# A change to a kernel

A Trainium2 kernel in raw Bass. Each change is traced through the code before it is run; then its result is given, and at the end why.

## The inputs

From the reference program:

~~~python
kernel_name = 'mk_gps_d2_gnn_r16_280b8b'
~~~

The reference program's inputs, by name, type and shape:

~~~text
x: float32 [3125, 256]
src: int32 [50000]
dst: int32 [50000]
edge_type_8: int32 [50000]
L0_gnn_W: float32 [8, 256, 256]
L0_gnn_attn_src: float32 [8, 32]
L0_gnn_attn_dst: float32 [8, 32]
L0_mix_W_qkv: float32 [256, 384]
L0_mix_W_out: float32 [128, 256]
L0_mix_b_out: float32 [256]
L0_ffn_Wr: float32 [256, 8]
L0_ffn_W1s: float32 [256, 1024]
L0_ffn_b1s: float32 [1024]
L0_ffn_W2s: float32 [1024, 256]
L0_ffn_b2s: float32 [256]
L0_ffn_W1p: float32 [8, 256, 1024]
L0_ffn_b1p: float32 [8, 1024]
L0_ffn_W2p: float32 [8, 1024, 256]
L0_ffn_b2p: float32 [8, 256]
L1_gnn_W1: float32 [256, 256]
L1_gnn_b1: float32 [256]
L1_gnn_W2: float32 [256, 256]
L1_gnn_att_src: float32 [256]
L1_gnn_att_dst: float32 [256]
L1_gnn_b2: float32 [256]
L1_mix_w_qkv: float32 [256, 768]
L1_mix_b_qkv: float32 [768]
L1_mix_norm_g: float32 [256]
L1_mix_norm_b: float32 [256]
L1_mix_w_fc1: float32 [256, 768]
L1_mix_b_fc1: float32 [768]
L1_mix_w_fc2: float32 [768, 256]
L1_mix_b_fc2: float32 [256]
L1_ffn_attention_mask: float32 [8, 1, 1, 256]
L1_ffn_wr: float32 [256, 1]
L1_ffn_br: float32 [1]
L1_ffn_w1: float32 [256, 1024]
L1_ffn_b1: float32 [1024]
L1_ffn_w2: float32 [1024, 256]
L1_ffn_b2: float32 [256]
~~~

## The kernel

This version passes the check below. Parts that the changes do not touch are left out, as marked.

~~~python
import itertools
from contextlib import ExitStack, contextmanager
import concourse.bass as bass
from concourse import mybir
ALU = mybir.AluOpType
ACT = mybir.ActivationFunctionType
AX = mybir.AxisListType
F32 = mybir.dt.float32
I32 = mybir.dt.int32
U32 = mybir.dt.uint32
P = 128
N = 3125
D = 256
DC = D // P
NT = (N + P - 1) // P
NP = NT * P
TAIL = N - (NT - 1) * P
U = 5
assert NT % U == 0
CREDIT = 5
# ... lines 21 to 24 left out
def before(u, slots, unroll=U):
    d = 1
    while ((u - d) % unroll) % slots != u % slots:
        d += 1
    return d
def earlier(i, u, slots, unroll=U):
    mine = [v for v in range(unroll) if v % slots == u % slots]
    return i * len(mine) + mine.index(u)
@contextmanager
def stage(nc, *names):
    here = next(STAGES)
    sems = [nc.alloc_semaphore(f"{n}_{here}") for n in names]
    with nc.Block() as block:
        yield (block, *sems)
    nc.clear_and_free_semaphores(sems)
    nc.all_engine_barrier()
class Mem:
    def __init__(self, nc):
        self.nc, self.ctx = nc, ExitStack()
    def __enter__(self):
        return self
    def __exit__(self, *a):
        return self.ctx.__exit__(*a)
    def sb(self, name, shape, dt=F32):
        return self.ctx.enter_context(self.nc.sbuf_tensor(name, shape, dt))
    def ps(self, name, shape, dt=F32):
        return self.ctx.enter_context(self.nc.psum_tensor(name, shape, dt))
def constants(nc, c, x, x_in):
    with Mem(nc) as m, stage(nc, "x_zeroed", "x_loaded", "iotas", "chain") as (block, x_zeroed, x_loaded, iotas, chain):
        part = c.part
        @block.gpsimd
        def _(pool):
            pool.iota(c.iota[:], [[1, P]], 0, 0, allow_small_or_imprecise_dtypes=True)
            pool.iota(part[:], [[0, 1]], 0, 1, allow_small_or_imprecise_dtypes=True)
            pool.iota(c.head[:], [[P, DC], [-D0, H0]], 0, 1, allow_small_or_imprecise_dtypes=True)
            pool.iota(c.token[:], [[P, NT]], 0, 1, allow_small_or_imprecise_dtypes=True).then_inc(iotas, 1)
        @block.sync
        def _(sp):
            full = (NT - 1) * P
            sp.dma_start(x[:, 0:NT - 1, :], x_in[0:full].rearrange("(t p) d -> p t d", p=P)).then_inc(x_loaded, 16)
            sp.wait_ge(x_zeroed, 1)
            sp.dma_start(x[0:TAIL, NT - 1, :], x_in[full:N]).then_inc(x_loaded, 16)
            sp.wait_ge(x_loaded, 32)
# ... lines 68 to 81 left out
        self.part = m.sb("part", [P, 1])
        self.iota = m.sb("iota", [P, P])
# ... lines 84 to 86 left out
        self.token = m.sb("token", [P, NT])
        self.valid = m.sb("valid", [P, NT])
        self.mask = m.sb("mask", [P, NT])
        self.ones = m.sb("ones", [P, P])
        self.ident = m.sb("ident", [P, P])
def layer_norm(nc, tag, c, x, xnt, xn=None, gain=None, bias=None):
    with Mem(nc) as m, stage(nc, *(tag + n for n in (
# ... lines 94 to 99 left out
        turn = m.ps(tag + "turn", [P, U, 512])
# ... lines 101 to 178 left out
def weights0(nc, c, a, cat):
    with Mem(nc) as m, stage(nc, "w_loaded", "av_loaded", "kv_loaded", "blocked", "turned", "kept", "scored") as (
# ... lines 181 to 184 left out
        turn = m.ps("turn0", [P, 2, 512])
        score = m.ps("score0", [P, DC, R0, 2 * H0])
        @block.sync
        def _(sp):
            sp.dma_start(w[:], a["L0_gnn_W"].rearrange("r o f -> (r o) f").rearrange("(q p) f -> p q f", p=P)).then_inc(w_loaded, 16)
            for s, n in enumerate(("attn_src", "attn_dst")):
                sp.dma_start(av[:, s, :], a["L0_gnn_" + n].rearrange("h d -> (h d)").rearrange("(k p) -> p k", p=P),
                             allow_slow_non_contiguous=True).then_inc(av_loaded, 16)
            sp.dma_start(cat[:, :, CK:COLS0], a["L0_mix_W_qkv"].rearrange("(k p) j -> p k j", p=P)[:, :, P:3 * P]).then_inc(kv_loaded, 16)
            sp.wait_ge(kv_loaded, 16)
# ... lines 195 to 225 left out
        def _(act):
            for r in range(R0):
                act.wait_ge(turned, r + 1)
                act.copy(cat[:, :, r * D:(r + 1) * D], turn[:, r % 2, :].rearrange("p (k o) -> p k o", k=DC)).then_inc(kept, 1)
def project0(nc, c, xnt, cat, values, source_scores, target, keys, vals):
    nb = len(CHUNKS0)
    with Mem(nc) as m, stage(nc, "staged", "used", "multiplied", "by_act", "by_dve", "stored0", "stored1", "zeroed") as (
            block, staged, used, multiplied, by_act, by_dve, stored0, stored1, zeroed):
        stored = (stored0, stored1)
# ... lines 235 to 241 left out
        def _(pool):
            with pool.Fori(0, NT // U) as i:
                for u in range(U):
                    t = i * U + u
                    pool.wait_ge(used, t - before(u, 2) + 1 + CREDIT)
                    pool.tensor_copy(slot[:, u % 2], xnt[:, :, bass.ts(t, P)]).then_inc(staged, 1)
# ... lines 248 to 303 left out
def linear_attention0(nc, c, a, keys, vals, g):
    scale = 32 ** -0.5
    with Mem(nc) as m, stage(nc, "loaded", "dve_did", "pe_did", "act_did", "exped") as (
# ... lines 307 to 314 left out
        inv = m.sb("inv0", [P, P])
# ... lines 316 to 318 left out
        turn = m.ps("mt0", [P, 512])
        rows = m.ps("mr0", [P, 512])
# ... lines 321 to 325 left out
        def _(sp):
            sp.dma_start(wq[:], a["L0_mix_W_qkv"].rearrange("(k p) j -> p k j", p=P)[:, :, 0:P]).then_inc(loaded, 16)
            sp.dma_start(wo[:], a["L0_mix_W_out"]).then_inc(loaded, 16)
# ... lines 329 to 351 left out
        def _(act):
            act.wait_ge(pe_did, 3)
            act.copy(wqt[:], turn[:, P:P + DC * P].rearrange("p (k f) -> p k f", k=DC)).then_inc(act_did, 1)
            act.wait_ge(dve_did, 5)
            act.activation(keys[:], keys[:], ACT.Exp).then_inc(exped, 1)
# ... lines 357 to 383 left out
        def _(pool):
            with pool.Fori(0, NT // U) as i:
                for u in range(U):
                    t = i * U + u
                    pool.wait_ge(multiplied, t - before(u, 2) + 1 + CREDIT)
                    pool.tensor_copy(slot[:, u % 2], xnt[:, :, bass.ts(t, P)]).then_inc(staged, 1)
# ... lines 390 to 401 left out
        def _(dve):
            dve.sem_inc(added, CREDIT)
            with dve.Fori(0, NT // U) as i:
                for u in range(U):
                    t = i * U + u
                    dve.wait_ge(multiplied, t + 1 + CREDIT)
                    dve.tensor_tensor(x[:, t, :], x[:, t, :], acc[:, u % 2, 0:D], ALU.add).then_inc(added, 1)
E = 50000
BLK = 256
NB = (E + BLK - 1) // BLK
G = NB + NT - 1
K2 = BLK // P
HALF = G // 2
# ... lines 415 to 417 left out
BH = NB // 2
# ... lines 419 to 424 left out
        self.step = m.sb("e_step", [HALF, 2, BLK])
        self.back = m.sb("e_back", [HALF, 2, BLK])
        self.first = m.sb("e_first", [HALF, 2, BLK])
        self.last = m.sb("e_last", [HALF, 2, BLK])
# ... lines 429 to 432 left out
def find_groups(nc, c, a, e, packed, tiles):
    with Mem(nc) as m, stage(nc, "zeroed", "loaded", "iotas", "packed", "stored", "counted", "chain",
# ... lines 435 to 441 left out
        cnt = m.sb("g_cnt", [BH, NT + 1])
# ... lines 443 to 450 left out
        cum = m.sb("g_cum", [P, NT])
        base = m.sb("g_base", [P, NT])
        base2 = m.sb("g_base2", [P, NT])
        gid = m.sb("g_gid", [P, 2])
# ... lines 455 to 461 left out
        row = m.sb("g_row", [P, 2], I32)
        tilei = m.sb("g_tilei", [P, 2], I32)
        got = m.sb("g_got", [HALF, 2, BLK], I32)
# ... lines 465 to 476 left out
        rows = m.sb("g_rows", [H0, 3, G])
# ... lines 478 to 481 left out
        turn = m.ps("g_turn", [P, 4, 512])
        trow = m.ps("g_trow", [P, 3, 512])
        @block.sync
        def _(sp):
# ... lines 486 to 497 left out
            for h in range(2):
                sp.dma_start(tiles[0, h * HALF:(h + 1) * HALF].rearrange("(g a) -> g a", a=1), tilei[0:HALF, h:h + 1],
                             allow_slow_non_contiguous=True).then_inc(tiles_out, 16)
# ... lines 501 to 504 left out
        def _(pool):
            pool.iota(gid[:], [[HALF, 2]], 0, 1, allow_small_or_imprecise_dtypes=True)
            pool.iota(tid[:], [[1, NT]], 0, 0, allow_small_or_imprecise_dtypes=True).then_inc(iotas, 1)
            pool.wait_ge(stored, 32)
            pool.wait_ge(chain, 17)
            for h in range(2):
                pool.indirect_dma_start(got[:, h, :], None, packed, bass.IndirectOffsetOnAxis(row[0:HALF, h:h + 1], 0)).then_inc(fetched, 16)
# ... lines 512 to 537 left out
        def _(dve):
            done = [0]
            def link(ins):
                done[0] += 1
                ins.then_inc(chain, 1)
                dve.wait_ge(chain, done[0])
# ... lines 544 to 594 left out
            for h in range(2):
                ins = dve.tensor_scalar(loc[:, h], f[:, 1, h], tile128[0:HALF, h:h + 1], None, ALU.add)
# ... lines 597 to 630 left out
def edge_scores(nc, tag, c, e, index, table, heads, target, by_relation, scores):
    width = R0 * heads if by_relation else 2
    with Mem(nc) as m, stage(nc, "indexed", "hot", "turned", "hot_kept", "matched", "chosen", "reduced", "summed", "scored",
# ... lines 634 to 636 left out
        rows = m.sb(tag + "rows", [P, U, K2, heads])
        one = m.sb(tag + "one", [P, 2, K2, P])
# ... lines 639 to 641 left out
        tot = m.sb(tag + "tot", [P, K2, heads])
        rid = m.sb(tag + "rid", [P, R0, heads])
        turn = m.ps(tag + "turn", [P, 2, K2, 256])
# ... lines 645 to 727 left out
def segment_softmax(nc, tag, c, e, heads, channels, scores):
    step = 512 // BLK
    pairs = [(h, q) for h in range(2) for q in range(0, channels, step)]
    with Mem(nc) as m, stage(nc, "turned", "kept", "scanned", "ends", "ends_turned", "rows", "carried", "carry_turned",
# ... lines 732 to 742 left out
        turn = m.ps(tag + "turn", [P, 4, 512])
# ... lines 744 to 839 left out
def aggregate(nc, tag, c, e, index, table, heads, weights, extra, acc):
    wide = D + extra
    with Mem(nc) as m, stage(nc, "indexed", "hot", "weighted", "ones", "multiplied", "added", "zeroed", "begun",
# ... lines 843 to 845 left out
        rows = m.sb(tag + "rows", [P, U, K2, D])
        one = m.sb(tag + "one", [P, 2, K2, P])
        msg = m.sb(tag + "msg", [P, 2, K2, wide]) if weights is not None else None
        part = m.ps(tag + "part", [P, 2, 512])
# ... lines 850 to 859 left out
        def _(act):
            act.wait_ge(zeroed, 1)
            with act.Fori(0, G // U) as i:
                for u in range(U):
                    g = i * U + u
                    act.wait_ge(added, g - U + 1 + CREDIT)
                    act.copy(idx[:, u, :], index[:, :, bass.ts(g, 1)].squeeze(2)).then_inc(indexed, 1)
# ... lines 867 to 883 left out
        def _(dve):
            if weights is not None:
                dve.memset(msg[:], 1.0)
            dve.memset(acc[:], 0.0).then_inc(zeroed, 1)
            dve.wait_ge(zeroed, 1)
            dve.sem_inc(added, CREDIT)
            def prepare(i, u):
                g = i * U + u
                dve.wait_ge(multiplied, g - before(u, 2) + 1 + CREDIT)
# ... lines 893 to 909 left out
            with dve.Fori(0, G // U) as i:
                for u in range(U):
# ... lines 912 to 918 left out
                    dve.wait_ge(added, g + CREDIT)
                    dve.tensor_tensor(acc[:, tile, :], acc[:, tile, :], part[:, u % 2, 0:wide], ALU.add).then_inc(added, 1)
def finish_attention0(nc, acc, x, degree):
    with Mem(nc) as m, stage(nc, "chain") as (block, chain):
        den = m.sb("f0_den", [P, NT, H0])
        inv = m.sb("f0_inv", [P, NT, H0])
        @block.vector
        def _(dve):
# ... lines 927 to 929 left out
            dve.reciprocal(inv[:], den[:]).then_inc(chain, 1)
            dve.wait_ge(chain, 2)
            v = acc[:, 0:NT, 0:D].rearrange("p t (h d) -> p t h d", h=H0)
            dve.tensor_tensor(v, v, inv[:].unsqueeze(3).broadcast_to([P, NT, H0, D0]), ALU.mult).then_inc(chain, 1)
            dve.wait_ge(chain, 3)
            dve.tensor_tensor(x[:], x[:], acc[:, 0:NT, 0:D], ALU.add)
def project(nc, tag, c, xnt, w, width, out, bias=None, masked=0):
    with Mem(nc) as m, stage(nc, "staged", "multiplied", "kept", "biased") as (block, staged, multiplied, kept, biased):
# ... lines 938 to 940 left out
        def _(pool):
            with pool.Fori(0, NT // U) as i:
                for u in range(U):
                    t = i * U + u
                    pool.wait_ge(multiplied, t - before(u, 2) + 1 + CREDIT)
                    pool.tensor_copy(slot[:, u % 2], xnt[:, :, bass.ts(t, P)]).then_inc(staged, 1)
        @block.tensor
        def _(pe):
            pe.sem_inc(multiplied, CREDIT)
            with pe.Fori(0, NT // U) as i:
                for u in range(U):
                    t = i * U + u
                    pe.wait_ge(staged, t + 1)
                    pe.wait_ge(kept, t - before(u, 2) + 1 + CREDIT)
# ... lines 955 to 961 left out
        def _(dve):
            dve.sem_inc(kept, CREDIT)
            with dve.Fori(0, NT // U) as i:
                for u in range(U):
                    t = i * U + u
                    dve.wait_ge(multiplied, t + 1 + CREDIT)
                    if masked:
                        last = dve.tensor_scalar(out[:, t, 0:masked], acc[:, u % 2, 0:masked], c.valid[:, bass.ts(t, 1)], None, ALU.mult)
                    if masked < width:
                        last = dve.tensor_copy(out[:, t, masked:width], acc[:, u % 2, masked:width])
# ... lines 972 to 978 stand in the diff
        inv = m.sb("r_inv", [P, NT])
        rw = m.sb("r_rw", [P, NT, NX])
# ... lines 981 to 988 stand in the diff
        @block.scalar
        def _(act):
            act.wait_ge(chain, 2)
            act.activation(logits[:], logits[:], ACT.Exp).then_inc(exped, 1)
        @block.vector
        def _(dve):
            done = [0]
            def link(ins):
                done[0] += 1
                ins.then_inc(chain, 1)
                dve.wait_ge(chain, done[0])
# ... lines 1000 to 1003 left out
            link(dve.reciprocal(inv[:], total[:]))
            link(dve.tensor_tensor(rw[:], logits[:], wide(inv[:]), ALU.mult))
            for n in range(2):
                link(dve.tensor_reduce(best[:, n], rw[:], AX.X, ALU.max))
                link(dve.tensor_tensor(same[:], rw[:], wide(best[:, n]), ALU.is_equal))
                link(dve.scalar_tensor_tensor(out=place[:], in0=same[:], scalar=-TOP_BIG, in1=numbers, op0=ALU.mult, op1=ALU.add))
                link(dve.tensor_reduce(first[:], place[:], AX.X, ALU.min))
                link(dve.tensor_scalar(first[:], first[:], TOP_BIG, None, ALU.add))
                link(dve.tensor_tensor(one[:, n], wide(first[:]), numbers, ALU.is_equal))
                if n == 0:
# ... lines 1014 to 1110 stand in the diff
        def _(sp):
            for dst, src in pairs:
                sp.dma_start(dst, src, allow_slow_non_contiguous=True).then_inc(loaded, 16)
            sp.wait_ge(loaded, 16 * len(pairs))
def row_of(v):
    return v.rearrange("(a d) -> a d", a=1)
def columns_of(v):
    return v.rearrange("(k p) -> p k", p=P)
def turn_tokens(nc, tag, c, x, xt):
    with Mem(nc) as m, stage(nc, "staged", "turned", "kept") as (block, staged, turned, kept):
        slot = m.sb(tag + "slot", [P, 2, D])
        turn = m.ps(tag + "turn", [P, 2, 512])
        @block.vector
        def _(dve):
            with dve.Fori(0, NT // U) as i:
                for u in range(U):
                    t = i * U + u
                    dve.wait_ge(turned, t - before(u, 2) + 1 + CREDIT)
                    dve.tensor_copy(slot[:, u % 2, :], x[:, t, :]).then_inc(staged, 1)
        @block.tensor
        def _(pe):
            pe.sem_inc(turned, CREDIT)
            with pe.Fori(0, NT // U) as i:
                for u in range(U):
                    t = i * U + u
                    pe.wait_ge(staged, t + 1)
                    pe.wait_ge(kept, t - before(u, 2) + 1 + CREDIT)
                    for k in range(DC):
                        last = pe.transpose(turn[:, u % 2, k * P:(k + 1) * P], slot[:, u % 2, k * P:(k + 1) * P], c.ident[:])
                    last.then_inc(turned, 1)
        @block.scalar
        def _(act):
            act.sem_inc(kept, CREDIT)
            with act.Fori(0, NT // U) as i:
                for u in range(U):
                    t = i * U + u
                    act.wait_ge(turned, t + 1 + CREDIT)
                    act.copy(xt[:, :, bass.ts(t, P)], turn[:, u % 2, 0:D].rearrange("p (k t) -> p k t", k=DC)).then_inc(kept, 1)
def source_table1(nc, h, degree, dinv, table):
    with Mem(nc) as m, stage(nc, "chain", "rooted", "stored") as (block, chain, rooted, stored):
        deg, root, r0, r1, r2, r3 = (m.sb("d_" + n, [P, NT]) for n in ("deg", "root", "r0", "r1", "r2", "r3"))
        @block.scalar
        def _(act):
            act.wait_ge(chain, 1)
            act.activation(root[:], deg[:], ACT.Sqrt).then_inc(rooted, 1)
        @block.vector
        def _(dve):
# ... lines 1158 to 1169 left out
            dve.tensor_tensor(h[:], h[:], dinv[:].unsqueeze(2).broadcast_to([P, NT, D]), ALU.mult).then_inc(chain, 1)
        @block.sync
        def _(sp):
            sp.wait_ge(chain, 7)
            sp.dma_start(table.rearrange("(t p) d -> p t d", p=P), h[:]).then_inc(stored, 16)
            sp.wait_ge(stored, 16)
def finish_gcn(nc, acc, h, dinv, bias):
    with stage(nc, "chain") as (block, chain):
        @block.vector
        def _(dve):
            dve.tensor_tensor(h[:], h[:], acc[:, 0:NT, :], ALU.add).then_inc(chain, 1)
            dve.wait_ge(chain, 1)
            dve.tensor_tensor(h[:], h[:], dinv[:].unsqueeze(2).broadcast_to([P, NT, D]), ALU.mult).then_inc(chain, 1)
            dve.wait_ge(chain, 2)
            dve.tensor_tensor(h[:], h[:], bias[:].unsqueeze(1).broadcast_to([P, NT, D]), ALU.add).then_inc(chain, 1)
            dve.wait_ge(chain, 3)
            dve.tensor_scalar(h[:], h[:], 0.0, None, ALU.max)
def tables2(nc, h, att, tmp, target, source_scores, table):
    with Mem(nc) as m, stage(nc, "chain", "stored") as (block, chain, stored):
# ... lines 1189 to 1191 left out
        def _(dve):
            dve.memset(target[:, NT, :], 0.0)
            for s in range(2):
                if s:
                    dve.wait_ge(chain, 2)
                dve.tensor_tensor(tmp[:, 0:NT, 0:D], h[:], att[:, s, :].unsqueeze(1).broadcast_to([P, NT, D]), ALU.mult).then_inc(chain, 1)
                dve.wait_ge(chain, 2 * s + 1)
                dve.tensor_reduce(sc[:, s, :], tmp[:, 0:NT, 0:D], AX.X, ALU.add).then_inc(chain, 1)
# ... lines 1200 to 1205 left out
        def _(sp):
            sp.dma_start(table.rearrange("(t p) d -> p t d", p=P), h[:]).then_inc(stored, 16)
            sp.wait_ge(chain, 4)
            sp.dma_start(source_scores.rearrange("(t p) a -> p (t a)", p=P), sc[:, 0, :], allow_slow_non_contiguous=True).then_inc(stored, 16)
            sp.wait_ge(stored, 32)
def finish_gat(nc, acc, h, degree, bias, x):
    with Mem(nc) as m, stage(nc, "chain") as (block, chain):
        some, n, inv_n, own, own2, own3, own4, den, den2, inv = (
            m.sb("fg_" + k, [P, NT]) for k in ("some", "n", "inv_n", "own", "own2", "own3", "own4", "den", "den2", "inv"))
        @block.vector
        def _(dve):
            done = [0]
            def link(ins):
                done[0] += 1
                ins.then_inc(chain, 1)
                dve.wait_ge(chain, done[0])
            def wide(v):
                return v[:].unsqueeze(2).broadcast_to([P, NT, D])
# ... lines 1224 to 1238 left out
def channel_attention1(nc, c, kv, wq, bq, g, bias):
    with Mem(nc) as m, stage(nc, "dve_did", "pe_did", "exped") as (block, dve_did, pe_did, exped):
# ... lines 1241 to 1249 left out
        inv = m.sb("c_inv", [P, DC])
        attt = m.sb("c_attt", [P, DC, P])
        acc = m.ps("c_acc", [P, DC, 512])
        turn = m.ps("c_turn", [P, 512])
# ... lines 1254 to 1279 left out
        def _(act):
            act.wait_ge(dve_did, 4)
            act.activation(att[:], att[:], ACT.Exp).then_inc(exped, 1)
# ... lines 1283 to 1313 left out
def select_top(nc, c, w, weights_row, gate):
    with Mem(nc) as m, stage(nc, "chain", "stored", "loaded", "counted", "turned") as (
            block, chain, stored, loaded, counted, turned):
        wide = m.sb("k_wide", [P, NP])
        above = m.sb("k_above", [P, NP])
        clean, cnt, low, cand, ind, scan, excl, pos, pos2, early, less, tie, sel = (
            m.sb("k_" + n, [P, NT]) for n in ("clean", "cnt", "low", "cand", "ind", "scan", "excl", "pos", "pos2", "early", "less", "tie", "sel"))
        best = m.sb("k_best", [P, 1])
# ... lines 1322 to 1324 left out
        tri = m.sb("k_tri", [P, P])
# ... lines 1326 to 1329 left out
        def _(sp):
            sp.wait_ge(chain, 2)
            sp.dma_start(weights_row.rearrange("a (t p) -> p (a t)", p=P), clean[:], allow_slow_non_contiguous=True).then_inc(stored, 16)
            sp.wait_ge(stored, 16)
            sp.dma_start(wide[:], weights_row.broadcast_to([P, NP])).then_inc(loaded, 16)
        @block.tensor
        def _(pe):
            pe.wait_ge(chain, 5)
            pe.transpose(tp[0:1, 0:P], best[:], c.ident[:]).then_inc(turned, 1)
            pe.wait_ge(chain, 6)
            pe.matmul(bp[:, 0:1], c.ones[0:1, :], edge1[:], start=True, stop=True).then_inc(turned, 1)
            pe.wait_ge(chain, 10)
            pe.matmul(pp[:, 0, 0:NT], tri[:], ind[:], start=True, stop=True)
            pe.matmul(pp[:, 1, 0:NT], c.ones[:], ind[:], start=True, stop=True).then_inc(turned, 1)
        @block.vector
        def _(dve):
            done = [0]
            def link(ins):
                done[0] += 1
                ins.then_inc(chain, 1)
                dve.wait_ge(chain, done[0])
            link(dve.tensor_tensor(low[:], w, c.valid[:], ALU.mult))
            link(dve.tensor_tensor(clean[:], low[:], c.mask[:], ALU.add))
            dve.wait_ge(loaded, 16)
            with dve.Fori(0, NT // U) as i:
                for u in range(U):
                    t = i * U + u
                    dve.wait_ge(counted, t + 1)
                    dve.tensor_scalar(above[:], wide[:], clean[:, bass.ts(t, 1)], 0.0, ALU.is_gt, ALU.add,
                                      accum_out=cnt[:, bass.ts(t, 1)]).then_inc(counted, 1)
# ... lines 1360 to 1363 left out
            dve.wait_ge(turned, 1)
            link(dve.tensor_reduce(edge1[:], tp[0:1, 0:P], AX.X, ALU.max))
            dve.wait_ge(turned, 2)
# ... lines 1367 to 1370 left out
            dve.wait_ge(turned, 3)
# ... lines 1372 to 1380 left out
        def _(act):
            act.sem_inc(counted, 1)
# ... lines 1383 to 1385 left out
        def _(dve):
            dve.tensor_tensor(x[:], x[:], y[:], ALU.add)
def store(nc, x, out):
    with stage(nc, "stored") as (block, stored):
        @block.sync
        def _(sp):
            full = (NT - 1) * P
            sp.dma_start(out[0:full].rearrange("(t p) d -> p t d", p=P), x[:, 0:NT - 1, :]).then_inc(stored, 16)
            sp.dma_start(out[full:N], x[0:TAIL, NT - 1, :]).then_inc(stored, 16)
            sp.wait_ge(stored, 32)
def debug(nc, name, ap, shape):
    with stage(nc, name + "_d") as (block, s):
        t = nc.dram_tensor(name, shape, F32).ap()
        @block.sync
        def _(sp):
            sp.dma_start(t, ap).then_inc(s, 16)
            sp.wait_ge(s, 16)
# ... lines 1403 to 1408 stand in the diff
    weights_row = nc.dram_tensor("weights_row", [1, NP], F32).ap()
    values = nc.dram_tensor("values0", [R0 * NP, D], F32).ap()
    source_scores = nc.dram_tensor("source_scores0", [R0 * NP, H0], F32).ap()
    with Mem(nc) as m:
        c = Consts(m)
        x = m.sb("x", [P, NT, D])
        xnt = m.sb("xnt", [P, DC, NP])
# ... lines 1416 to 1421 stand in the diff
            debug(nc, "dbg_first", e.first[:], [HALF, 2, BLK])
            debug(nc, "dbg_last", e.last[:], [HALF, 2, BLK])
            debug(nc, "dbg_cont", e.cont[:], [H0, G + 1])
            debug(nc, "dbg_through", e.through[:], [H0, G + 2])
            return
        layer_norm(nc, "ln0_", c, x, xnt)
        with Mem(nc) as m0:
            target = m0.sb("target0", [P, NT + 1, R0 * H0])
            with Mem(nc) as m1:
                cat = m1.sb("cat0", [P, DC, COLS0])
                keys = m1.sb("keys0", [P, NT, P])
# ... lines 1433 to 1440 left out
            with Mem(nc) as m1:
                scores = m1.sb("scores0", [P, K2, G, H0])
                acc = m1.sb("acc_0", [P, NT + 1, D + H0 + 1])
                edge_scores(nc, "es0_", c, e, e.value_row, source_scores, H0, target, True, scores)
                if DEBUG == 3:
                    debug(nc, "dbg_s", scores[:], [P, K2, G, H0])
                segment_softmax(nc, "sm0_", c, e, H0, H0, scores)
                if DEBUG == 3:
                    debug(nc, "dbg_w", scores[:], [P, K2, G, H0])
                aggregate(nc, "ag0_", c, e, e.value_row, values, H0, scores, H0 + 1, acc)
                finish_attention0(nc, acc, x, degree)
                if DEBUG == 3:
# ... lines 1453 to 1470 stand in the diff
        with Mem(nc) as m0:
            h = m0.sb("h1", [P, NT, D])
            dinv = m0.sb("dinv", [P, NT])
            with Mem(nc) as m1:
                xn = m1.sb("xn1", [P, NT, D])
                layer_norm(nc, "ln2_", c, x, xnt, xn)
                with Mem(nc) as m2:
                    w1 = m2.sb("gw1", [P, DC, D])
                    load(nc, (w1[:], a["L1_gnn_W1"].rearrange("(k p) d -> p k d", p=P)))
                    project(nc, "p1_", c, xnt, w1, D, h)
# ... lines 1481 to 1510 left out
            with Mem(nc) as m1:
                w2 = m1.sb("gw2", [P, DC, D])
# ... lines 1513 to 1528 left out
                    debug(nc, "dbg_x2", x[:], [P, NT, D])
        with Mem(nc) as m0:
            xn = m0.sb("xn2", [P, NT, D])
            wr = m0.sb("wr2", [P, DC, 1])
            br = m0.sb("br2", [1, 1])
            w = m0.sb("w2", [P, NT, 1])
            gate = m0.sb("gate2", [P, NT, 1])
            load(nc, (wr[:], a["L1_ffn_wr"].rearrange("(k p) e -> p k e", p=P)), (br[:], row_of(a["L1_ffn_br"])))
            layer_norm(nc, "ln4_", c, x, xnt, xn)
            project(nc, "pw_", c, xnt, wr, 1, w, br)
            select_top(nc, c, w[:, :, 0], weights_row, gate)
# ... lines 1540 to 1546 stand in the diff
    "L0_mix_" + n for n in ("W_qkv", "W_out", "b_out")] + [
    "L0_ffn_" + n for n in ("Wr", "W1s", "b1s", "W2s", "b2s", "W1p", "b1p", "W2p", "b2p")] + [
    "L1_gnn_" + n for n in ("W1", "b1", "W2", "att_src", "att_dst", "b2")] + [
    "L1_mix_" + n for n in ("w_qkv", "b_qkv", "norm_g", "norm_b", "w_fc1", "b_fc1", "w_fc2", "b_fc2")] + [
    "L1_ffn_" + n for n in ("wr", "br", "w1", "b1", "w2", "b2")]
def kernel(**inputs):
    import numpy as _np
    import concourse.bacc as _bacc
    from concourse import mybir as _mybir
    from concourse.bass_utils import run_bass_kernel_spmd as _run
    nc = _bacc.Bacc("TRN2", target_bir_lowering=False, num_devices=1)
# ... lines 1558 to 1566 left out
~~~

## The check

Each version is built for the chip and then run in the instruction-level simulator with its race detector on. The run must end, and the outputs must be finite and agree with the reference within bounds. A version can fail by a data race, a semaphore race, a deadlock, NaN or inf, wrong values, a read of memory that it has not written, or a refusal by the build. The simulator fills memory that was never written with NaN and refuses most reads of bytes that still belong to an earlier tile.

## Change 1, to the kernel above

~~~diff
--- before.py
+++ after.py
@@ -972,7 +972,7 @@
                     last.then_inc(kept, 1)
 NX = 8
 TOP_BIG = 1.0e6
-def route(nc, c, logits, gate):
+def route(nc, c, logits, one, best):
     with Mem(nc) as m, stage(nc, "chain", "exped") as (block, chain, exped):
         top = m.sb("r_top", [P, NT])
         total = m.sb("r_total", [P, NT])
@@ -981,8 +981,6 @@
         same = m.sb("r_same", [P, NT, NX])
         place = m.sb("r_place", [P, NT, NX])
         first = m.sb("r_first", [P, NT])
-        one = m.sb("r_one", [P, 2, NT, NX])
-        best = m.sb("r_best", [P, 2, NT])
         def wide(v):
             return v.unsqueeze(2).broadcast_to([P, NT, NX])
         numbers = c.iota[:, 0:NX].unsqueeze(1).broadcast_to([P, NT, NX])
@@ -1014,97 +1012,260 @@
                     link(dve.scalar_tensor_tensor(out=rw[:], in0=one[:, 0], scalar=-4.0, in1=rw[:], op0=ALU.mult, op1=ALU.add))
             link(dve.tensor_tensor(total[:], best[:, 0], best[:, 1], ALU.add))
             link(dve.reciprocal(inv[:], total[:]))
-            link(dve.tensor_tensor(best[:], best[:], inv[:].unsqueeze(1).broadcast_to([P, 2, NT]), ALU.mult))
+            dve.tensor_tensor(best[:], best[:], inv[:].unsqueeze(1).broadcast_to([P, 2, NT]), ALU.mult)
+GM = 256
+NG = 2 * N // GM + NX
+NSLOT = NG * GM
+assert NG % 2 == 0
+def place_tokens(nc, c, one, slots, expert):
+    with Mem(nc) as m, stage(nc, "chain", "summed") as (block, chain, summed):
+        tri = m.sb("pl_tri", [P, P])
+        cnt = m.sb("pl_cnt", [P, NT, NX])
+        keep = m.sb("pl_keep", [P, NX, NT])
+        tot = m.sb("pl_tot", [P, NX, NT])
+        cum = m.sb("pl_cum", [P, NX, NT])
+        ng1, ng2, cumg, base, gid = (m.sb("pl_" + n, [P, NG]) for n in ("ng1", "ng2", "cumg", "base", "gid"))
+        ngi = m.sb("pl_ngi", [P, NX], I32)
+        pos = m.sb("pl_pos", [P, NX, NT])
+        mine = m.sb("pl_mine", [P, 2, NT, NX])
+        row = m.sb("pl_row", [P, 2, NT])
+        spare = m.sb("pl_spare", [P, 2, NT])
+        less = m.sb("pl_less", [P, NG, NX])
+        ps = m.ps("pl_ps", [P, 2, 512])
+        @block.tensor
+        def _(pe):
+            pe.wait_ge(chain, 3)
+            flat = cnt[:].rearrange("p t e -> p (t e)")
+            pe.matmul(ps[:, 0, 0:NT * NX], tri[:], flat, start=True, stop=True)
+            pe.matmul(ps[:, 1, 0:NT * NX], c.ones[:], flat, start=True, stop=True).then_inc(summed, 1)
+        @block.vector
+        def _(dve):
+            done = [0]
+            def link(ins):
+                done[0] += 1
+                ins.then_inc(chain, 1)
+                dve.wait_ge(chain, done[0])
+            link(dve.tensor_scalar(tri[:], c.iota[:], c.part[:, 0:1], None, ALU.is_gt))
+            link(dve.tensor_tensor(cnt[:], one[:, 0], one[:, 1], ALU.add))
+            link(dve.tensor_tensor(cnt[:], cnt[:], c.valid[:].unsqueeze(2).broadcast_to([P, NT, NX]), ALU.mult))
+            link(dve.memset(keep[:], 1.0))
+            link(dve.memset(keep[:, :, 0:1], 0.0))
+            dve.wait_ge(summed, 1)
+            link(dve.tensor_copy(tot[:], ps[:, 1, 0:NT * NX].rearrange("p (t e) -> p e t", e=NX)))
+            link(dve.tensor_tensor_scan(cum[:].rearrange("p e t -> p (e t)"), keep[:].rearrange("p e t -> p (e t)"),
+                                        tot[:].rearrange("p e t -> p (e t)"), 0.0, ALU.mult, ALU.add))
+            link(dve.tensor_scalar(ng1[:, 0:NX], cum[:, :, NT - 1], float(GM - 1), None, ALU.add))
+            link(dve.tensor_copy(ngi[:], ng1[:, 0:NX]))
+            link(dve.tensor_scalar(ngi[:], ngi[:], GM.bit_length() - 1, None, ALU.arith_shift_right))
+            link(dve.tensor_copy(ng2[:, 0:NX], ngi[:]))
+            link(dve.tensor_tensor_scan(cumg[:, 0:NX], c.ones[:, 0:NX], ng2[:, 0:NX], 0.0, ALU.mult, ALU.add))
+            link(dve.tensor_tensor(base[:, 0:NX], cumg[:, 0:NX], ng2[:, 0:NX], ALU.subtract))
+            link(dve.tensor_scalar(base[:, 0:NX], base[:, 0:NX], float(GM), None, ALU.mult))
+            link(dve.tensor_tensor(pos[:], cum[:], tot[:], ALU.subtract))
+            link(dve.tensor_tensor(pos[:], pos[:], base[:, 0:NX].unsqueeze(2).broadcast_to([P, NX, NT]), ALU.add))
+            link(dve.tensor_tensor(pos[:], pos[:], ps[:, 0, 0:NT * NX].rearrange("p (t e) -> p e t", e=NX), ALU.add))
             for n in range(2):
-                link(dve.tensor_tensor(one[:, n], one[:, n], wide(best[:, n]), ALU.mult))
-            dve.tensor_tensor(gate[:], one[:, 0], one[:, 1], ALU.add)
-def mlp(nc, tag, c, xnt, x, act_func, hidden, solo, many=None, gate=None):
+                link(dve.tensor_tensor(mine[:, n], one[:, n], pos[:].rearrange("p e t -> p t e"), ALU.mult))
+            link(dve.tensor_reduce(row[:], mine[:], AX.X, ALU.add))
+            for n in range(2):
+                link(dve.tensor_scalar(spare[:, n], c.token[:], float(NSLOT - N + n * P), None, ALU.add))
+                link(dve.tensor_tensor(row[:, n], row[:, n], spare[:, n], ALU.subtract))
+                link(dve.tensor_tensor(row[:, n], row[:, n], c.valid[:], ALU.mult))
+                link(dve.tensor_tensor(row[:, n], row[:, n], spare[:, n], ALU.add))
+            link(dve.tensor_copy(slots[:], row[:]))
+            link(dve.tensor_tensor(less[:], cumg[:, 0:NX].unsqueeze(1).broadcast_to([P, NG, NX]),
+                                   c.iota[:, 0:NG].unsqueeze(2).broadcast_to([P, NG, NX]), ALU.is_le))
+            link(dve.tensor_reduce(gid[:], less[:], AX.X, ALU.add))
+            dve.tensor_scalar(expert[:], gid[:], float(NX - 1), None, ALU.min)
+def zero_rows(nc, rows):
+    with Mem(nc) as m, stage(nc, "zeroed", "stored") as (block, zeroed, stored):
+        z = m.sb("z_z", [P, 8, D])
+        @block.vector
+        def _(dve):
+            dve.memset(z[:], 0.0).then_inc(zeroed, 1)
+        @block.sync
+        def _(sp):
+            sp.wait_ge(zeroed, 1)
+            for q in range(NSLOT // (8 * P)):
+                sp.dma_start(rows[q * 8 * P:(q + 1) * 8 * P].rearrange("(k p) d -> p k d", p=P), z[:]).then_inc(stored, 16)
+            sp.wait_ge(stored, 16 * (NSLOT // (8 * P)))
+def scatter_tokens(pool, xn, slots, rows, scattered):
+    for n in range(2):
+        for t in range(NT):
+            pool.indirect_dma_start(rows, bass.IndirectOffsetOnAxis(slots[:, n, t:t + 1], 0), xn[:, t, :], None).then_inc(scattered, 16)
+    pool.wait_ge(scattered, 16 * 2 * NT)
+def run_experts(nc, c, rows, out_rows, expert, w1p, b1p, w2p, b2p, hidden):
+    fb = hidden // P
+    gt = GM // P
+    with Mem(nc) as m, stage(nc, "loaded0", "loaded1", "turned", "kept", "up", "shaped", "down", "out0", "out1",
+                             "stored0", "stored1") as (
+            block, loaded0, loaded1, turned, kept, up, shaped, down, out0, out1, stored0, stored1):
+        loaded, out_made, stored = (loaded0, loaded1), (out0, out1), (stored0, stored1)
+        w1 = m.sb("x_w1", [P, 2, DC, hidden])
+        w2 = m.sb("x_w2", [P, 2, fb, D])
+        b1 = m.sb("x_b1", [P, 2, fb])
+        b2 = m.sb("x_b2", [P, 2, D])
+        xr = m.sb("x_xr", [P, 2, gt, D])
+        xt = m.sb("x_xt", [P, DC, GM])
+        hid = m.sb("x_hid", [P, fb, GM])
+        y = m.sb("x_y", [P, 2, gt, D])
+        turn = m.ps("x_turn", [P, DC, GM])
+        up_ps = m.ps("x_up", [P, 3, 512])
+        down_ps = m.ps("x_down", [P, gt, 512])
+        @block.sync
+        def _(sp):
+            def load(b, g):
+                e = sp.value_load(expert[0:1, bass.ds(g, 1)], min_val=0, max_val=NX - 1)
+                sp.dma_start(xr[:, b], rows[bass.ds(g * GM, GM)].rearrange("(k p) d -> p k d", p=P)).then_inc(loaded[b], 16)
+                sp.dma_start(w1[:, b], w1p[e].rearrange("(k p) f -> p k f", p=P)).then_inc(loaded[b], 16)
+                sp.dma_start(b1[:, b], b1p[e].rearrange("(k p) -> p k", p=P), allow_slow_non_contiguous=True).then_inc(loaded[b], 16)
+                sp.dma_start(w2[:, b], w2p[e].rearrange("(k p) f -> p k f", p=P)).then_inc(loaded[b], 16)
+                sp.dma_start(b2[:, b], b2p[e].rearrange("(a d) -> a d", a=1).broadcast_to([P, D])).then_inc(loaded[b], 16)
+            def save(b, g, i):
+                sp.wait_ge(out_made[b], i + 1)
+                sp.dma_start(out_rows[bass.ds(g * GM, GM)].rearrange("(k p) d -> p k d", p=P), y[:, b]).then_inc(stored[b], 16)
+            for b in range(2):
+                sp.sem_inc(stored[b], 16)
+                load(b, b)
+            with sp.Fori(0, NG // 2 - 1) as i:
+                for b in range(2):
+                    save(b, i * 2 + b, i)
+                    load(b, i * 2 + 2 + b)
+            for b in range(2):
+                save(b, NG - 2 + b, NG // 2 - 1)
+            for b in range(2):
+                sp.wait_ge(stored[b], 16 * (NG // 2 + 1))
+        @block.tensor
+        def _(pe):
+            with pe.Fori(0, NG // 2) as i:
+                for b in range(2):
+                    g = i * 2 + b
+                    pe.wait_ge(loaded[b], (i + 1) * 80)
+                    pe.wait_ge(kept, g + 1)
+                    for k in range(DC):
+                        for j in range(gt):
+                            last = pe.transpose(turn[:, k, j * P:(j + 1) * P], xr[:, b, j, k * P:(k + 1) * P], c.ident[:])
+                    last.then_inc(turned, 1)
+                    pe.wait_ge(kept, g + 2)
+                    for f in range(fb):
+                        pe.wait_ge(shaped, g * fb + f + 1 - before(f, 3, fb) + CREDIT)
+                        for k in range(DC):
+                            last = pe.matmul(up_ps[:, f % 3, 0:GM], w1[:, b, k, f * P:(f + 1) * P], xt[:, k, :], start=(k == 0), stop=(k == DC - 1))
+                        last.then_inc(up, 1)
+                    pe.wait_ge(shaped, (g + 1) * fb + CREDIT)
+                    for j in range(gt):
+                        pe.wait_ge(out_made[1 - b], i + b + 1)
+                        for f in range(fb):
+                            last = pe.matmul(down_ps[:, j, 0:D], hid[:, f, j * P:(j + 1) * P], w2[:, b, f, :], start=(f == 0), stop=(f == fb - 1))
+                        last.then_inc(down, 1)
+        @block.scalar
+        def _(act):
+            act.sem_inc(kept, 1)
+            act.sem_inc(shaped, CREDIT)
+            with act.Fori(0, NG // 2) as i:
+                for b in range(2):
+                    g = i * 2 + b
+                    act.wait_ge(turned, g + 1)
+                    act.copy(xt[:], turn[:]).then_inc(kept, 1)
+                    for f in range(fb):
+                        act.wait_ge(up, g * fb + f + 1)
+                        act.activation(hid[:, f, :], up_ps[:, f % 3, 0:GM], ACT.Gelu, bias=b1[:, b, f:f + 1]).then_inc(shaped, 1)
+        @block.vector
+        def _(dve):
+            dve.sem_inc(out_made[1], 1)
+            with dve.Fori(0, NG // 2) as i:
+                for b in range(2):
+                    g = i * 2 + b
+                    dve.wait_ge(stored[b], (i + 1) * 16)
+                    for j in range(gt):
+                        dve.wait_ge(down, g * gt + j + 1)
+                        last = dve.tensor_tensor(y[:, b, j, :], down_ps[:, j, 0:D], b2[:, b, :], ALU.add)
+                    last.then_inc(out_made[b], 1)
+def gather_experts(nc, x, slots, best, out_rows):
+    depth = 4
+    with Mem(nc) as m, stage(nc, "added", *(f"got{s}" for s in range(depth))) as (block, added, *got):
+        y = m.sb("y_y", [P, depth, 2, D])
+        @block.gpsimd
+        def _(pool):
+            for t in range(NT):
+                if t >= depth:
+                    pool.wait_ge(added, 2 * (t - depth + 1))
+                for n in range(2):
+                    pool.indirect_dma_start(y[:, t % depth, n, :], None, out_rows,
+                                            bass.IndirectOffsetOnAxis(slots[:, n, t:t + 1], 0)).then_inc(got[t % depth], 16)
+        @block.vector
+        def _(dve):
+            for t in range(NT):
+                dve.wait_ge(got[t % depth], 32 * (t // depth + 1))
+                for n in range(2):
+                    if n:
+                        dve.wait_ge(added, 2 * t + 1)
+                    dve.scalar_tensor_tensor(out=x[:, t, :], in0=y[:, t % depth, n, :], scalar=best[:, n, t:t + 1],
+                                             in1=x[:, t, :], op0=ALU.mult, op1=ALU.add).then_inc(added, 1)
+def mlp(nc, tag, c, xnt, x, act_func, hidden, weights, gate=None, scatter=None):
     fb = hidden // P
     chunk = U * P
     half = chunk // 2
-    n_many = 0 if many is None else many[0].shape[0]
-    with Mem(nc) as m, stage(nc, "loaded0", "loaded1", "freed0", "freed1", "up", "shaped", "down", "added", "biased") as (
-            block, loaded0, loaded1, freed0, freed1, up, shaped, down, added, biased):
-        loaded, freed = (loaded0, loaded1), (freed0, freed1)
-        nbuf = 2 if n_many else 1
-        w1 = m.sb(tag + "w1", [P, nbuf, DC, hidden])
-        w2 = m.sb(tag + "w2", [P, nbuf, fb, D])
-        b1 = m.sb(tag + "b1", [P, nbuf, fb])
-        b2 = m.sb(tag + "b2", [P, nbuf, D])
+    with Mem(nc) as m, stage(nc, "loaded", "up", "shaped", "down", "added", "biased", "scattered") as (
+            block, loaded, up, shaped, down, added, biased, scattered):
+        w1 = m.sb(tag + "w1", [P, DC, hidden])
+        w2 = m.sb(tag + "w2", [P, fb, D])
+        b1 = m.sb(tag + "b1", [P, fb])
+        b2 = m.sb(tag + "b2", [P, D])
         hid = m.sb(tag + "hid", [P, fb, chunk])
         up_ps = m.ps(tag + "up", [P, 2, 2, 512])
         down_ps = m.ps(tag + "down", [P, 2, 512])
-        def experts(eng, step):
-            step(0, 0, 0, None)
-            if n_many:
-                with eng.Fori(0, n_many // 2) as i:
-                    step(1, i, i * 2 + 1, i * 2)
-                    step(0, i + 1, i * 2 + 2, i * 2 + 1)
+        @block.gpsimd
+        def _(pool):
+            if scatter is not None:
+                scatter_tokens(pool, *scatter, scattered)
         @block.sync
         def _(sp):
-            sp.sem_inc(freed0, 1)
-            sp.sem_inc(freed1, 1)
-            def load(b, used, seq, e):
-                sp.wait_ge(freed[b], used + 1)
-                a1, c1, a2, c2 = solo if e is None else (w[e] for w in many)
-                sp.dma_start(w1[:, b], a1.rearrange("(k p) f -> p k f", p=P)).then_inc(loaded[b], 16)
-                sp.dma_start(b1[:, b], c1.rearrange("(k p) -> p k", p=P), allow_slow_non_contiguous=True).then_inc(loaded[b], 16)
-                sp.dma_start(w2[:, b], a2.rearrange("(k p) f -> p k f", p=P)).then_inc(loaded[b], 16)
-                sp.dma_start(b2[:, b], c2.rearrange("(a d) -> a d", a=1).broadcast_to([P, D])).then_inc(loaded[b], 16)
-            experts(sp, load)
+            a1, c1, a2, c2 = weights
+            sp.dma_start(w1[:], a1.rearrange("(k p) f -> p k f", p=P)).then_inc(loaded, 16)
+            sp.dma_start(b1[:], columns_of(c1), allow_slow_non_contiguous=True).then_inc(loaded, 16)
+            sp.dma_start(w2[:], a2.rearrange("(k p) f -> p k f", p=P)).then_inc(loaded, 16)
+            sp.dma_start(b2[:], row_of(c2).broadcast_to([P, D])).then_inc(loaded, 16)
         @block.tensor
         def _(pe):
-            def run(b, used, seq, e):
-                with pe.Fori(0, NT // U) as j:
-                    q = seq * (NT // U) + j
-                    pe.wait_ge(loaded[b], (used + 1) * 64)
+            pe.wait_ge(loaded, 64)
+            with pe.Fori(0, NT // U) as j:
+                for f in range(fb):
+                    pe.wait_ge(shaped, j * fb + f - 2 + 1 + CREDIT)
+                    for n in range(2):
+                        for k in range(DC):
+                            last = pe.matmul(up_ps[:, f % 2, n, 0:half], w1[:, k, f * P:(f + 1) * P],
+                                             xnt[:, k, bass.ds(j * chunk + n * half, half)], start=(k == 0), stop=(k == DC - 1))
+                    last.then_inc(up, 1)
+                pe.wait_ge(shaped, (j + 1) * fb + CREDIT)
+                for u in range(U):
+                    pe.wait_ge(added, j * U + u - before(u, 2) + 1 + CREDIT)
                     for f in range(fb):
-                        pe.wait_ge(shaped, q * fb + f - 2 + 1 + CREDIT)
-                        for n in range(2):
-                            for k in range(DC):
-                                last = pe.matmul(up_ps[:, f % 2, n, 0:half], w1[:, b, k, f * P:(f + 1) * P],
-                                                 xnt[:, k, bass.ds(j * chunk + n * half, half)], start=(k == 0), stop=(k == DC - 1))
-                        last.then_inc(up, 1)
-                    pe.wait_ge(shaped, (q + 1) * fb + CREDIT)
-                    for u in range(U):
-                        pe.wait_ge(added, q * U + u - before(u, 2) + 1 + CREDIT)
-                        for f in range(fb):
-                            last = pe.matmul(down_ps[:, u % 2, 0:D], hid[:, f, u * P:(u + 1) * P], w2[:, b, f, :],
-                                             start=(f == 0), stop=(f == fb - 1))
-                        last.then_inc(down, 1)
-            experts(pe, run)
+                        last = pe.matmul(down_ps[:, u % 2, 0:D], hid[:, f, u * P:(u + 1) * P], w2[:, f, :],
+                                         start=(f == 0), stop=(f == fb - 1))
+                    last.then_inc(down, 1)
         @block.scalar
         def _(act):
             act.sem_inc(shaped, CREDIT)
-            def run(b, used, seq, e):
-                with act.Fori(0, NT // U) as j:
-                    q = seq * (NT // U) + j
-                    for f in range(fb):
-                        act.wait_ge(up, q * fb + f + 1)
-                        act.activation(hid[:, f, :].rearrange("p (n t) -> p n t", n=2), up_ps[:, f % 2, :, 0:half],
-                                       act_func, bias=b1[:, b, f:f + 1]).then_inc(shaped, 1)
-            experts(act, run)
+            with act.Fori(0, NT // U) as j:
+                for f in range(fb):
+                    act.wait_ge(up, j * fb + f + 1)
+                    act.activation(hid[:, f, :].rearrange("p (n t) -> p n t", n=2), up_ps[:, f % 2, :, 0:half],
+                                   act_func, bias=b1[:, f:f + 1]).then_inc(shaped, 1)
         @block.vector
         def _(dve):
             dve.sem_inc(added, CREDIT)
-            def run(b, used, seq, e):
-                with dve.Fori(0, NT // U) as j:
-                    dve.wait_ge(loaded[b], (used + 1) * 64)
-                    for u in range(U):
-                        t = j * U + u
-                        n = seq * NT + t
-                        weight = 1.0 if gate is None or (many is not None and e is None) else (
-                            gate[:, t, 0:1] if e is None else gate[:, t, bass.ds(e, 1)])
-                        dve.wait_ge(down, n + 1)
-                        dve.scalar_tensor_tensor(out=x[:, t, :], in0=down_ps[:, u % 2, 0:D], scalar=weight,
-                                                 in1=x[:, t, :], op0=ALU.mult, op1=ALU.add).then_inc(added, 1)
-                        dve.wait_ge(added, n + 1 + CREDIT)
-                        last = dve.scalar_tensor_tensor(out=x[:, t, :], in0=b2[:, b, :], scalar=weight,
-                                                        in1=x[:, t, :], op0=ALU.mult, op1=ALU.add)
-                        last.then_inc(biased, 1)
-                dve.wait_ge(biased, (seq + 1) * NT)
-                dve.sem_inc(freed[b], 1)
-            experts(dve, run)
+            dve.wait_ge(loaded, 64)
+            with dve.Fori(0, NT // U) as j:
+                for u in range(U):
+                    t = j * U + u
+                    weight = 1.0 if gate is None else gate[:, t, 0:1]
+                    dve.scalar_tensor_tensor(out=x[:, t, :], in0=b2[:], scalar=weight,
+                                             in1=x[:, t, :], op0=ALU.mult, op1=ALU.add).then_inc(biased, 1)
+                    dve.wait_ge(biased, t + 1)
+                    dve.wait_ge(down, t + 1)
+                    dve.scalar_tensor_tensor(out=x[:, t, :], in0=down_ps[:, u % 2, 0:D], scalar=weight,
+                                             in1=x[:, t, :], op0=ALU.mult, op1=ALU.add).then_inc(added, 1)
 def load(nc, *pairs):
     with stage(nc, "loaded") as (block, loaded):
         @block.sync
@@ -1403,6 +1564,8 @@
 def program(nc, a, out):
     packed = nc.dram_tensor("packed", [NB, BLK], I32).ap()
     tiles = nc.dram_tensor("tiles", [1, G], I32).ap()
+    expert_in = nc.dram_tensor("expert_in", [NSLOT + 2 * P, D], F32).ap()
+    expert_out = nc.dram_tensor("expert_out", [NSLOT + 2 * P, D], F32).ap()
     rows1 = nc.dram_tensor("rows1", [NP, D], F32).ap()
     rows2 = nc.dram_tensor("rows2", [NP, D], F32).ap()
     source_scores2 = nc.dram_tensor("source_scores2", [NP, 1], F32).ap()
@@ -1416,6 +1579,7 @@
         e = Edges(m)
         degree = m.sb("degree", [P, NT])
         constants(nc, c, x, a["x"])
+        zero_rows(nc, expert_in)
         find_groups(nc, c, a, e, packed, tiles)
         if DEBUG == 2:
             debug(nc, "dbg_local", e.local[:], [P, 2, K2, HALF])
@@ -1453,18 +1617,24 @@
                     debug(nc, "dbg_x", x[:], [P, NT, D])
                     debug(nc, "dbg_deg", degree[:], [P, NT])
                     return
-        layer_norm(nc, "ln1_", c, x, xnt)
         with Mem(nc) as m0:
             wr = m0.sb("wr0", [P, DC, NX])
             logits = m0.sb("logits", [P, NT, NX])
-            gate = m0.sb("gate", [P, NT, NX])
+            one = m0.sb("one", [P, 2, NT, NX])
+            best = m0.sb("best", [P, 2, NT])
+            slots = m0.sb("slots", [P, 2, NT], I32)
+            expert = m0.sb("expert", [P, NG], I32)
             load(nc, (wr[:], a["L0_ffn_Wr"].rearrange("(k p) e -> p k e", p=P)))
-            project(nc, "rt_", c, xnt, wr, NX, logits)
-            route(nc, c, logits, gate)
-            if DEBUG == 4:
-                debug(nc, "dbg_gate", gate[:], [P, NT, NX])
-            mlp(nc, "ff0_", c, xnt, x, ACT.Gelu, 1024, tuple(a["L0_ffn_" + n] for n in ("W1s", "b1s", "W2s", "b2s")),
-                tuple(a["L0_ffn_" + n] for n in ("W1p", "b1p", "W2p", "b2p")), gate)
+            with Mem(nc) as m1:
+                xn = m1.sb("xn0", [P, NT, D])
+                layer_norm(nc, "ln1_", c, x, xnt, xn)
+                project(nc, "rt_", c, xnt, wr, NX, logits)
+                route(nc, c, logits, one, best)
+                place_tokens(nc, c, one, slots, expert)
+                mlp(nc, "ff0_", c, xnt, x, ACT.Gelu, 1024, tuple(a["L0_ffn_" + n] for n in ("W1s", "b1s", "W2s", "b2s")),
+                    scatter=(xn, slots, expert_in))
+            run_experts(nc, c, expert_in, expert_out, expert, *(a["L0_ffn_" + n] for n in ("W1p", "b1p", "W2p", "b2p")), 1024)
+            gather_experts(nc, x, slots, best, expert_out)
             if DEBUG == 4:
                 debug(nc, "dbg_x", x[:], [P, NT, D])
                 return
@@ -1540,7 +1710,7 @@
             if DEBUG == 5:
                 debug(nc, "dbg_g", gate[:], [P, NT, 1])
             add(nc, x, xn)
-            mlp(nc, "ff2_", c, xnt, x, ACT.Gelu_apprx_tanh, 1024, tuple(a["L1_ffn_" + n] for n in ("w1", "b1", "w2", "b2")), None, gate)
+            mlp(nc, "ff2_", c, xnt, x, ACT.Gelu_apprx_tanh, 1024, tuple(a["L1_ffn_" + n] for n in ("w1", "b1", "w2", "b2")), gate)
         store(nc, x, out)
 DEBUG = 0
 INPUTS = ["x", "src", "dst", "edge_type_8"] + ["L0_gnn_" + n for n in ("W", "attn_src", "attn_dst")] + [
~~~

### Trace

1. The diff, hunk by hunk.
- `route`: takes `one`, `best` from the caller; ends at the normalised `best`.
- `place_tokens`: new; `tri`, counts, scans, `slots`, `expert`; PSUM `pl_ps`, 2 banks; semaphores `chain`, `summed`.
- `zero_rows`, `scatter_tokens`: new; DRAM `expert_in`.
- `run_experts`: new; two-deep `w1,w2,b1,b2,xr,y`, single `xt,hid`; PSUM 1+3+2 banks; semaphores `loaded`, `out_made`, `stored` per buffer, and `turned,kept,up,shaped,down`.
- `gather_experts`: new; `y_y` four deep, `got0..3`, `added`.
- `mlp`: one weight set, optional Pool scatter, bias added first.
- `program`: two DRAM tensors, new calls, `xn0`; last `mlp` call loses `None`.

2. Sizes. N=3125 gives NT=25 and NP=3200. NG = 6250//256 + 8 = 32, NSLOT = 8192. Each expert wastes less than one group, so 24 full groups plus 8 bound the total. `c.iota[:, 0:NG]` uses 32 of 128 columns.

3. `route`: does the unlinked last `best` write matter? Its reader is `gather_experts`, several stages later, past `nc.all_engine_barrier()`. `one` is unchanged after the loop, except that it is no longer multiplied by the gate, which the placing needs. Closed.

4. `place_tokens`: PE waits `chain` 3, which is `tri`, the sum, and the valid product. `pl_ps` is 200 columns in each of two banks, and DVE waits `summed` 1, incremented by the second matmul; the Trainium skill's TensorE page says matmuls complete in program order, so bank 0 is ready too. `keep` is zero at t=0, so the scan restarts per expert. `ng1` to `ngi` is an integer copy, then a shift by 8, giving ceil(count/256). A vector instruction has at most one PSUM input here: `pos` with `ps[:, 0]`. Closed.

5. Spare rows. For an invalid token 3125..3199, `spare` = token + 8192 - 3125 + 128n, so 8192..8266 and 8320..8394, under 8448. Valid rows are `spare` plus the difference, exact in fp32. `row` for a valid token is below 8192. `expert` is capped at 7, within `max_val=NX - 1`. Closed.

6. `zero_rows`: 8 DMAs of 1024 rows cover 8192; the stage waits 128. Its barrier puts them before the scatter. The scatter has 50 DMAs on distinct rows, and Pool waits 16*2*25 = 800. Closed as to indices; how the detector treats indirect rows cannot be seen here.

7. `mlp`: PE waits `shaped` j*8+f-1+5; at j=0,f=0 that is 4, met by CREDIT 5. DVE order is bias, `biased` t+1, `down` t+1, then add. `added` waits t-before+1+5. `up_ps` is 4 banks and `down_ps` 2. All 64 of `loaded` are awaited by PE and DVE; ACT follows `up`. Closed.

8. `run_experts`, inner buffers. `turn` is [128,2,256] fp32, 2048 bytes, one bank; PE waits `kept` g+1 with the initial 1, so ACT has read group g-1. `up_ps`: before(0,3,8)=2, before(2,3,8)=5, before(3,3,8)=3; the slot's last reader is always awaited. `hid` for g+1 is written after `up` of g+1, which PE completes after `down` of g. Closed.

9. `out_made`. DVE does `dve.sem_inc(out_made[1], 1)` and nothing for `out_made[0]`; later each group adds 1 to its own. Does `pe.wait_ge(out_made[1 - b], i + b + 1)` fit?
- i=0,b=0: out1 >= 1, met by the seed.
- i=0,b=1: out0 >= 2. Group 0 gives out0 = 1. The second increment is group 2's, which needs PE to get past group 1.
So PE stops at group 1's down matmuls for ever. DVE then waits `down` 3, with `down` at 2. This is certain unless something stops the run earlier.

10. The same seed on SP: `sp.wait_ge(out_made[b], i + 1)` in `save`. Trip i=0:
- b=0: out0 >= 1, real; store of `y[:, 0]`, then `load(0, 2)`. Group 0's PE, ACT and DVE readers have finished by then. Safe.
- b=1: out1 >= 1, met by the seed alone. The store then reads `y[:, 1]`, which DVE writes only in group 1, after `down` 3. No write of these bytes under this name comes before that store.
- Next `load(1, 3)` overwrites `xr[:, 1]`, `w1[:, 1]`, `b1[:, 1]`, `w2[:, 1]`, `b2[:, 1]`.

11. What orders `load(1, 3)` after group 1's readers? SP's last real wait is out0 >= 1, which covers group 0 only. PE in group 1 reads `xr[:, 1]` in its transposes and `w1[:, 1]` in sixteen matmuls after `pe.wait_ge(loaded[b], (i + 1) * 80)`; ACT reads `b1[:, 1]`. None of these signals SP before the reload. The DMA writes and the PE reads are unordered: a data race on SBUF. DVE finishing group 0 and PE working group 1 happen side by side, so the overlap is real in time too.

12. The `loaded1` count shares the fault: the reload's increments are not ordered against PE's wait for 80. The Trainium skill's DMA page warns that two DMAs in flight on one semaphore can fill each other's count. This is secondary.

13. `gather_experts`: `got[t%4]` waits 32*(t//4+1), refilled after `added` 2(t-3); both reads of the slot are covered. SBUF growth in the expert stage is about 50 KiB, beside x and xnt at 25 KiB each, with `xn0` released; no space concern shows.

14. Weighing. Three faults come from the seed and the b=1 count: the early store of unwritten `y[:, 1]`, the reload racing group 1's reads, and PE's wait for out0 >= 2. The hang ends any run that gets that far, but the unordered accesses come first, in trip i=0, before PE reaches its stuck wait or while it is in the up matmuls. The unwritten read is a plain DMA copy and may be reported instead. With the race detector on, the forecast is a data race in `run_experts`, with the hang as the nearest alternative.

Verdict before the run: it fails with a data race (chance of passing: 3 in 100).

### Result

The version read memory that it had not written, or went out of bounds.

~~~text
RuntimeError: Attempt to read data for sbuf tensor x_y (id: 197) accessed memory that's potentially conflicting with
  - ff0_hid (line 49, 
~~~

## Trying a fix

Step 10 names it: the seed lets SP store `x_y` early, over `ff0_hid` bytes (line 49 is `ff0_hid`'s; message cut). Step 9's hang shares it. Counts must follow the seed. Likewise, `gather_experts` reads never-written `expert_out` rows from 8192; limit the last tile to `TAIL` partitions.

~~~diff
--- before.py
+++ after.py
@@ -1123,5 +1123,5 @@
                 sp.dma_start(b2[:, b], b2p[e].rearrange("(a d) -> a d", a=1).broadcast_to([P, D])).then_inc(loaded[b], 16)
             def save(b, g, i):
-                sp.wait_ge(out_made[b], i + 1)
+                sp.wait_ge(out_made[b], i + b + 1)
                 sp.dma_start(out_rows[bass.ds(g * GM, GM)].rearrange("(k p) d -> p k d", p=P), y[:, b]).then_inc(stored[b], 16)
             for b in range(2):
@@ -1155,5 +1155,5 @@
                     pe.wait_ge(shaped, (g + 1) * fb + CREDIT)
                     for j in range(gt):
-                        pe.wait_ge(out_made[1 - b], i + b + 1)
+                        pe.wait_ge(out_made[1 - b], i + 1)
                         for f in range(fb):
                             last = pe.matmul(down_ps[:, j, 0:D], hid[:, f, j * P:(j + 1) * P], w2[:, b, f, :], start=(f == 0), stop=(f == fb - 1))
@@ -1192,6 +1192,7 @@
                     pool.wait_ge(added, 2 * (t - depth + 1))
                 for n in range(2):
-                    pool.indirect_dma_start(y[:, t % depth, n, :], None, out_rows,
-                                            bass.IndirectOffsetOnAxis(slots[:, n, t:t + 1], 0)).then_inc(got[t % depth], 16)
+                    live = P if t < NT - 1 else TAIL
+                    pool.indirect_dma_start(y[0:live, t % depth, n, :], None, out_rows,
+                                            bass.IndirectOffsetOnAxis(slots[0:live, n, t:t + 1], 0)).then_inc(got[t % depth], 16)
         @block.vector
         def _(dve):
@@ -1201,6 +1202,7 @@
                     if n:
                         dve.wait_ge(added, 2 * t + 1)
-                    dve.scalar_tensor_tensor(out=x[:, t, :], in0=y[:, t % depth, n, :], scalar=best[:, n, t:t + 1],
-                                             in1=x[:, t, :], op0=ALU.mult, op1=ALU.add).then_inc(added, 1)
+                    live = P if t < NT - 1 else TAIL
+                    dve.scalar_tensor_tensor(out=x[0:live, t, :], in0=y[0:live, t % depth, n, :], scalar=best[0:live, n, t:t + 1],
+                                             in1=x[0:live, t, :], op0=ALU.mult, op1=ALU.add).then_inc(added, 1)
 def mlp(nc, tag, c, xnt, x, act_func, hidden, weights, gate=None, scatter=None):
     fb = hidden // P
~~~

SP now needs out0 >= i + 1 and out1 >= i + 2, so each store and reload follows DVE's work on that group. PE needs i + 1 of either buffer, which is the preceding group; the last waits, 16 and 17, are both reached. The gather on 53 partitions keeps its semaphore totals and leaves the padding rows of `x` as they were. The main risk is a fault later in the program or in the detector's view of indirect rows. Chance of passing: 77 in 100.

The patched version passed the check.

The run confirms that the check passes; the patched version was not run on a chip. By the code the patch cures both waits on `out_made` and waits for no higher counts than the data needs. Seeding `out_made[0]` as well, waiting `i + 2` in `save` and leaving PE's line alone, would also mend them. The `TAIL` hunk only spares padding rows, which `store` leaves out. No run tested it alone, so its need is not proven.

## Why change 1 failed

The seed stands for one use of buffer 1 before group 0, so every wait on `out_made[1]` must count one more than the groups it needs; a wait on `out_made[0]` must not. Before the change there was no `run_experts` and no `y`, so these lines had no earlier protection.

The refusal is the checker's stated rule; the missing order follows from the code.

By the code there is a second fault, which no run showed: a row gathered by index must have been written. `run_experts` stores 32*256 = 8192 rows, and invalid tokens point past them.

A chip would be harmed (not run): by the code, group 1's output rows would receive stale bytes, and PE would later stop for ever.

The trace in hindsight. Step 10 found the cause; step 14 ranked it wrongly. "the unordered accesses come first" was never checked against SP's order: `save(b, i * 2 + b, i)` stands before `load(b, i * 2 + 2 + b)`, so the store of `y[:, 1]` is issued before the reload in step 11 exists. That read is refused by itself, whatever the timing of PE.

The hang of step 9, the reload race of step 11 and the `loaded1` race of step 12 are real by the code but come later. The patched version has none of them.

Step 5 closed the spare rows on the bound 8448, and step 13 checked only slot reuse and space. Neither asked who writes `expert_out` rows 8192..8266 and 8320..8394, which `gather_experts` reads for invalid tokens. The patched version does not read them.

To carry over. When one of two alternating semaphores is seeded for one waiter, count the seed in every other wait on it. When rows are gathered by index, check that each row was written, not only that it is in bounds.
